# Start-up of the mixer phase: finer waits before the first projections, warm-up matmuls on zeros, and a later place for the edge-term work

A Trainium2 kernel in raw Bass, reviewed for correctness before it was run.

## The reference

~~~python
import numpy as np
import jax
import jax.numpy as jnp
def _softmax(x, axis=-1):
    return jax.nn.softmax(x, axis=axis)
def _gelu(x):
    return jax.nn.gelu(x, approximate=True)
def _silu(x):
    return jax.nn.silu(x)
def _sigmoid(x):
    return jax.nn.sigmoid(x)
def _layernorm(x, axis=-1, eps=1e-05):
    m = jnp.mean(x, axis=axis, keepdims=True)
    v = jnp.var(x, axis=axis, keepdims=True)
    return (x - m) / jnp.sqrt(v + eps)
def _scatter_add(tgt, idx, src, axis=0):
    return tgt.at[idx].add(src)
def _segment_sum(src, seg, n):
    return jax.ops.segment_sum(src, seg, n)
kernel_name = 'mk_decoder_postln_d1_seqx_r4_12008f'
def setup_inputs(seed: int=0):
    np.random.seed(seed)
    _w = jnp.asarray
    def _rec_inputs():
        import jax
        import jax.numpy as jnp
        _rk = jax.random.key(seed)
        x = -0.0002928 + 1 * jax.random.normal(jax.random.fold_in(_rk, 1), (16, 256, 256), jnp.float32)
        _lenS = 256 - jax.random.randint(jax.random.fold_in(_rk, 7), (16,), 0, max(1, 256 // 4) + 1, jnp.int32)
        _lenS2 = 256 - jax.random.randint(jax.random.fold_in(_rk, 8), (16,), 0, max(1, 256 // 4) + 1, jnp.int32)
        _ctx_1024P = jax.random.normal(jax.random.fold_in(_rk, 11), (16, 16, 256), jnp.float32)
        _ctx_1024c = jax.random.dirichlet(jax.random.fold_in(_rk, 511), 0.3 * jnp.ones((16,), jnp.float32), (16, 256))
        _ctx_1024t = jnp.einsum('bsk,bkd->bsd', _ctx_1024c, _ctx_1024P)
        _ctx_1024t = _ctx_1024t * jax.lax.rsqrt(jnp.mean(jnp.square(_ctx_1024t)) + 1e-12) * 0.953939
        ctx_1024 = -1.39393e-06 + 0.999914 * (_ctx_1024t + 0.3 * jax.random.normal(jax.random.fold_in(_rk, 611), (16, 256, 256), jnp.float32))
        return (x, ctx_1024)
    x, ctx_1024 = _rec_inputs()
    def _L0_attn_setup():
        import jax, jax.numpy as jnp
        import numpy as np
        B_, S_, IN_, H_, N_, K_ = (8, 512, 256, 512, 32, 4)
        key = jax.random.key(seed)
        ks = jax.random.split(key, 8)
        rn = lambda k, shape, s: jax.random.normal(k, shape, jnp.float32) * s
        return {'x': rn(ks[0], (B_, S_, IN_), 1.0), 'W_in': rn(ks[1], (2 * H_, IN_), 0.02), 'b_in': jnp.zeros((2 * H_,), jnp.float32), 'conv_w': rn(ks[2], (H_, 1, K_), 0.1), 'conv_b': jnp.zeros((H_,), jnp.float32), 'W_ssm': rn(ks[3], (N_, H_), 0.02), 'b_ssm': jnp.zeros((N_,), jnp.float32), 'A': -jnp.eye(N_, dtype=jnp.float32), 'Bv': rn(ks[4], (N_,), 0.01), 'Cv': rn(ks[5], (N_,), 0.01), 'Dv': jnp.ones((H_,), jnp.float32), 'W_out': rn(ks[6], (IN_, H_), 0.02), 'b_out': jnp.zeros((IN_,), jnp.float32)}
    _L0_attn_all = _L0_attn_setup()
    _L0_attn_in = {k: v for k, v in _L0_attn_all.items() if k in ('W_in', 'b_in', 'conv_w', 'conv_b', 'W_ssm', 'b_ssm', 'A', 'Bv', 'Cv', 'Dv', 'W_out', 'b_out')}
    del _L0_attn_all
    def _L0_xattn_setup():
        import jax, jax.numpy as jnp
        import numpy as np
        EMBED_DIM = 256
        NUM_HEADS = 16
        HEAD_DIM = EMBED_DIM // NUM_HEADS
        key = jax.random.key(seed)
        ks = jax.random.split(key, 11)
        B, N, C = (2, 512, EMBED_DIM)
        s = 1.0 / np.sqrt(C)
        return {'query': jax.random.normal(ks[0], (B, N, C), jnp.float32), 'key': jax.random.normal(ks[1], (B, N, C), jnp.float32), 'value': jax.random.normal(ks[2], (B, N, C), jnp.float32), 'Wq': jax.random.normal(ks[3], (C, C), jnp.float32) * s, 'bq': jnp.zeros((C,), jnp.float32), 'Wk': jax.random.normal(ks[4], (C, C), jnp.float32) * s, 'bk': jnp.zeros((C,), jnp.float32), 'Wv': jax.random.normal(ks[5], (C, C), jnp.float32) * s, 'bv': jnp.zeros((C,), jnp.float32), 'Wo': jax.random.normal(ks[6], (C, C), jnp.float32) * s, 'bo': jnp.zeros((C,), jnp.float32)}
    _L0_xattn_all = _L0_xattn_setup()
    _L0_xattn_in = {k: v for k, v in _L0_xattn_all.items() if k in ('Wq', 'bq', 'Wk', 'bk', 'Wv', 'bv', 'Wo', 'bo')}
    del _L0_xattn_all
    def _L0_ffn_setup():
        import jax, jax.numpy as jnp
        import numpy as np
        N_EXPERTS = 8
        CAP_FACTOR = 1.25
        BATCH, SEQ, DMODEL, DFF = (4, 512, 256, 1024)
        key = jax.random.key(seed)
        k0, k1, k2, k3 = jax.random.split(key, 4)
        x = jax.random.normal(k0, (BATCH, SEQ, DMODEL), dtype=jnp.float32)
        Wr = jax.random.normal(k1, (DMODEL, N_EXPERTS), dtype=jnp.float32) * 0.02
        W1 = jax.random.normal(k2, (N_EXPERTS, DMODEL, DFF), dtype=jnp.float32) * 0.02
        W2 = jax.random.normal(k3, (N_EXPERTS, DFF, DMODEL), dtype=jnp.float32) * 0.02
        return {'x': x, 'Wr': Wr, 'W1': W1, 'W2': W2}
    _L0_ffn_all = _L0_ffn_setup()
    _L0_ffn_in = {k: v for k, v in _L0_ffn_all.items() if k in ('Wr', 'W1', 'W2')}
    del _L0_ffn_all
    return {'x': x, 'ctx_1024': ctx_1024, 'L0_attn_W_in': _L0_attn_in['W_in'], 'L0_attn_b_in': _L0_attn_in['b_in'], 'L0_attn_conv_w': _L0_attn_in['conv_w'], 'L0_attn_conv_b': _L0_attn_in['conv_b'], 'L0_attn_W_ssm': _L0_attn_in['W_ssm'], 'L0_attn_b_ssm': _L0_attn_in['b_ssm'], 'L0_attn_A': _L0_attn_in['A'], 'L0_attn_Bv': _L0_attn_in['Bv'], 'L0_attn_Cv': _L0_attn_in['Cv'], 'L0_attn_Dv': _L0_attn_in['Dv'], 'L0_attn_W_out': _L0_attn_in['W_out'], 'L0_attn_b_out': _L0_attn_in['b_out'], 'L0_xattn_Wq': _L0_xattn_in['Wq'], 'L0_xattn_bq': _L0_xattn_in['bq'], 'L0_xattn_Wk': _L0_xattn_in['Wk'], 'L0_xattn_bk': _L0_xattn_in['bk'], 'L0_xattn_Wv': _L0_xattn_in['Wv'], 'L0_xattn_bv': _L0_xattn_in['bv'], 'L0_xattn_Wo': _L0_xattn_in['Wo'], 'L0_xattn_bo': _L0_xattn_in['bo'], 'L0_ffn_Wr': _L0_ffn_in['Wr'], 'L0_ffn_W1': _L0_ffn_in['W1'], 'L0_ffn_W2': _L0_ffn_in['W2']}
def reference(x, ctx_1024, L0_attn_W_in, L0_attn_b_in, L0_attn_conv_w, L0_attn_conv_b, L0_attn_W_ssm, L0_attn_b_ssm, L0_attn_A, L0_attn_Bv, L0_attn_Cv, L0_attn_Dv, L0_attn_W_out, L0_attn_b_out, L0_xattn_Wq, L0_xattn_bq, L0_xattn_Wk, L0_xattn_bk, L0_xattn_Wv, L0_xattn_bv, L0_xattn_Wo, L0_xattn_bo, L0_ffn_Wr, L0_ffn_W1, L0_ffn_W2):
    import jax
    import jax.numpy as jnp
    def _L0_attn_ref(x, W_in, b_in, conv_w, conv_b, W_ssm, b_ssm, A, Bv, Cv, Dv, W_out, b_out):
        import jax, jax.numpy as jnp
        import numpy as np
        B_, S_, IN_, H_, N_, K_ = (8, 512, 256, 512, 32, 4)
        resid = x
        xz = x @ W_in.T + b_in
        xh, gate = jnp.split(xz, 2, axis=-1)
        K = conv_w.shape[-1]
        xc = jnp.transpose(xh, (0, 2, 1))
        xc = jax.lax.conv_general_dilated(xc, conv_w, window_strides=(1,), padding=[(K - 1, 0)], dimension_numbers=('NCH', 'OIH', 'NCH'), feature_group_count=xc.shape[1])
        xc = xc + conv_b[None, :, None]
        xh = jax.nn.silu(jnp.transpose(xc, (0, 2, 1)))
        x_ssm = xh @ W_ssm.T + b_ssm
        def step(h, u):
            h = h @ A.T + u * Bv
            return (h, h @ Cv)
        h0 = jnp.zeros((x.shape[0], A.shape[0]), x.dtype)
        _, s = jax.lax.scan(step, h0, jnp.swapaxes(x_ssm, 0, 1))
        s = jnp.swapaxes(s, 0, 1)
        ssm_out = s[..., None] * xh + Dv * xh
        y = ssm_out * jax.nn.silu(gate)
        y = y @ W_out.T + b_out
        return y + resid
    def _L0_xattn_ref(query, key, value, Wq, bq, Wk, bk, Wv, bv, Wo, bo):
        import jax, jax.numpy as jnp
        import numpy as np
        EMBED_DIM = 256
        NUM_HEADS = 16
        HEAD_DIM = EMBED_DIM // NUM_HEADS
        B, N, C = query.shape
        H, D = (NUM_HEADS, HEAD_DIM)
        q = query @ Wq.T + bq
        k = key @ Wk.T + bk
        v = value @ Wv.T + bv
        q = q.reshape(B, N, H, D).transpose(0, 2, 1, 3)
        k = k.reshape(B, N, H, D).transpose(0, 2, 1, 3)
        v = v.reshape(B, N, H, D).transpose(0, 2, 1, 3)
        scores = jnp.einsum('bhqd,bhkd->bhqk', q, k) / jnp.sqrt(jnp.asarray(D, q.dtype))
        attn = jax.nn.softmax(scores, axis=-1)
        out = jnp.einsum('bhqk,bhkd->bhqd', attn, v)
        out = out.transpose(0, 2, 1, 3).reshape(B, N, C)
        return out @ Wo.T + bo
    def _L0_ffn_ref(x, Wr, W1, W2):
        import jax, jax.numpy as jnp
        import numpy as np
        N_EXPERTS = 8
        CAP_FACTOR = 1.25
        BATCH, SEQ, DMODEL, DFF = (4, 512, 256, 1024)
        B, S, D = x.shape
        E = W1.shape[0]
        cap = int(CAP_FACTOR * B * S / E)
        t = x.reshape(-1, D)
        probs = jax.nn.softmax(t @ Wr, axis=-1)
        idx = jnp.argmax(probs, axis=-1)
        pmax = jnp.max(probs, axis=-1)
        onehot = jax.nn.one_hot(idx, E, dtype=jnp.int32)
        pos = jnp.sum(jnp.cumsum(onehot, axis=0) * onehot, axis=-1) - 1
        kept = pos < cap
        flat = idx * cap + jnp.minimum(pos, cap - 1)
        disp = jnp.zeros((E * cap, D), t.dtype).at[flat].add(t * kept[:, None].astype(t.dtype))
        ein = disp.reshape(E, cap, D)
        h = jax.nn.relu(jnp.einsum('ecd,edf->ecf', ein, W1))
        eout = jnp.einsum('ecf,efd->ecd', h, W2).reshape(E * cap, D)
        comb = jnp.where(kept[:, None], eout[flat], t)
        factor = jnp.where(kept, pmax, jnp.ones_like(pmax))
        out = (comb * factor[:, None]).reshape(B, S, D)
        return out
    x = _layernorm(x + _L0_attn_ref(x, L0_attn_W_in, L0_attn_b_in, L0_attn_conv_w, L0_attn_conv_b, L0_attn_W_ssm, L0_attn_b_ssm, L0_attn_A, L0_attn_Bv, L0_attn_Cv, L0_attn_Dv, L0_attn_W_out, L0_attn_b_out), axis=-1)
    x = _layernorm(x + _L0_xattn_ref(x, ctx_1024, ctx_1024, L0_xattn_Wq, L0_xattn_bq, L0_xattn_Wk, L0_xattn_bk, L0_xattn_Wv, L0_xattn_bv, L0_xattn_Wo, L0_xattn_bo), axis=-1)
    x = _layernorm(x + _L0_ffn_ref(x, L0_ffn_Wr, L0_ffn_W1, L0_ffn_W2), axis=-1)
    return x
_drawn_inputs = setup_inputs
def setup_inputs(seed=0):
    import zlib
    import numpy as np
    out = dict(_drawn_inputs(seed))
    spreads = {'L0_attn_b_in': (0.0, 0.1),
     'L0_attn_conv_b': (0.0, 0.1),
     'L0_attn_b_ssm': (0.0, 0.1),
     'L0_attn_Dv': (1.0, 0.2),
     'L0_attn_b_out': (0.0, 0.1),
     'L0_xattn_bq': (0.0, 0.1),
     'L0_xattn_bk': (0.0, 0.1),
     'L0_xattn_bv': (0.0, 0.1),
     'L0_xattn_bo': (0.0, 0.1)}
    factors = {}
    for name, (base, spread) in spreads.items():
        noise = np.random.default_rng([zlib.crc32(name.encode()), seed]).standard_normal(out[name].shape)
        drawn = base * np.exp(spread * noise) if base else spread * noise
        out[name] = jnp.asarray(drawn.astype(out[name].dtype))
    for name, factor in factors.items():
        out[name] = (out[name] * factor).astype(out[name].dtype)
    return out
~~~

## The kernel before

This version passed the check below.

Parts that the change does not touch are left out, as marked.

~~~python
from contextlib import ExitStack
import concourse.bass as bass
from concourse import mybir
F32 = mybir.dt.float32
F32R = mybir.dt.float32r
BF16 = mybir.dt.bfloat16
I32 = mybir.dt.int32
U32 = mybir.dt.uint32
ALU = mybir.AluOpType
ACT = mybir.ActivationFunctionType
AX = mybir.AxisListType
P = 128
B, S, D = 16, 256, 256
H, NS, K = 512, 32, 4
NH, HD = 16, 16
E, CAP, F = 8, 640, 1024
NT = B * S
KD = D // P
MH = H // P
EPS = 1e-5
G = 2
NG = B // G
GT = G * S
L = 16
NC = S // L
Q4 = L // 4
FAR = float(1 << 20)
ROW = D + 2
# ... lines 29 to 41 left out
def mixer_in(nc, T, PS, sem, c, dram):
    gated = c["gated"]
    HI, LO = 0, 1
    PARTS = ((HI, HI), (HI, LO), (LO, HI))
# ... lines 46 to 53 left out
    x_raw = T("x_raw", [P, 2, KD, GT], F32)
    xt = [T("x_hi", [P, 2, KD, GT], F32R), T("x_lo", [P, 2, KD, GT], F32R)]
    conv = T("conv", [P, 3, G, S], F32)
    xh = T("xh", [P, 2, MH, GT], F32)
# ... lines 58 to 66 left out
    w_loc = T("w_loc", [P, Q4, NS], F32)
    w_lag = T("w_lag", [P, 4, 4, NS], F32)
    ends = T("ends", [P, 4, B], F32)
    s_all = T("s_all", [P, 4, B], F32)
    ps_xh = PS("ps_xh", [P, 4, 512], F32)
    ps_gate = PS("ps_gate", [P, 2, 512], F32)
    ps_u = PS("ps_u", [P, 512], F32)
    ps_set = PS("ps_set", [P, 512], F32)
    w_here, x_here, a_here = sem("w_here"), [sem("x_even"), sem("x_odd")], sem("a_here")
    b_here, w_hi, w_lo, x_hi, x_lo = sem("b_here"), sem("w_hi"), sem("w_lo"), sem("x_hi"), sem("x_lo")
    xh_mm, gate_mm, u_mm = sem("xh_mm"), sem("gate_mm"), sem("u_mm")
    init_ready, conv_ready, xh_ready = sem("init_ready"), sem("conv_ready"), sem("xh_ready")
    gate_ready, gated_done, u_ready = sem("gate_ready"), sem("gated_done"), sem("u_ready")
    conv_step, edge_step = sem("conv_step"), sem("edge_step")
    pow_mm, pow_copied, tables, zeroed = sem("pow_mm"), sem("pow_copied"), sem("tables"), sem("zeroed")
    end_mm, ends_ready, s_mm, s_ready = sem("end_mm"), sem("ends_ready"), sem("s_mm"), sem("s_ready")
    st_mm, st_ready = sem("st_mm"), sem("st_ready")
    LEVELS = 8
    LEVEL_AT = {(level // 2, 2 * (level % 2)): level for level in range(LEVELS)}
    def powers(level):
        n = 1 << level
        turned = 3 * NS if level < 4 else P
        return (ps_set[:, 0:n], ps_set[:, P:P + n * NS] if level < 4 else None, ps_set[0:NS, 3 * P:4 * P],
                ps_set[0:NS, turned:turned + NS])
    with nc.Block() as block:
        @block.sync
        def _(sp):
            def load_x(g):
                need(sp, x_lo, g - 1)
                sp.dma_start(x_raw[:, g % 2], dram["x_t"][:, g * GT:(g + 1) * GT].rearrange("(k p) t -> p k t", p=P)
                             ).then_inc(x_here[g % 2], 16)
            load_x(0)
            sp.dma_start(w_raw[:], dram["w_in"].rearrange("(k p) (a m n) -> p k a m n", p=P, a=2, m=MH)
                         ).then_inc(w_here, 16)
            sp.dma_start(bias_in[:], dram["b_in"]).then_inc(b_here, 16)
            sp.dma_start(bias_cv[:], dram["conv_b"]).then_inc(b_here, 16)
            sp.dma_start(taps[:], dram["conv_w"]).then_inc(b_here, 16)
            sp.dma_start(a_rep[:, 0, :], dram["a_rep"]).then_inc(a_here, 16)
            sp.dma_start(a_tr[:, 0, :], dram["a_tr"]).then_inc(a_here, 16)
            sp.dma_start(cw[:, 0:1], dram["c_rep"]).then_inc(a_here, 16)
            sp.dma_start(pw[:, 0, :], dram["eye_rep"]).then_inc(a_here, 16)
            sp.dma_start(b_col[:], dram["b_rep"]).then_inc(a_here, 16)
            sp.dma_start(w_ssm[:], dram["w_ssm"].rearrange("(k p) n -> p k n", p=P)).then_inc(a_here, 16)
            sp.dma_start(bias_ssm[:], dram["b_ssm"]).then_inc(a_here, 16)
            for g in range(1, NG):
                load_x(g)
            for tile, source in c["loads"]:
                sp.dma_start(tile, source).then_inc(c["loaded"], 16)
            sp.wait_ge(c["blank_ready"], 2)
            sp.dma_start(dram["rows"].rearrange("(t p) r -> p t r", p=P),
                         c["blank"][:, None, :].to_broadcast([P, E * CAP // P, ROW])).then_inc(c["rows_blank"], 16)
            sp.wait_ge(st_ready, 1)
            for cq in range(4):
                sp.dma_start(dram["scan"].rearrange("b (q c i) -> q b c i", q=4, c=4)[cq],
                             c["s_rows"][B * cq:B * (cq + 1), :].rearrange("p (c n) -> p c n", c=4)[:, :, 0:L]
                             ).then_inc(c["scan_out"], 16)
        @block.gpsimd
        def _(pool):
            nc.gpsimd.memset(c["blank"][:, 0:D], 0.0).then_inc(c["blank_ready"], 1)
            nc.gpsimd.memset(c["blank"][:, D:ROW], FAR).then_inc(c["blank_ready"], 1)
            for g in range(NG):
                for m in range(MH):
                    pool.wait_ge(xh_ready, MH * g + m + 1)
                    pool.wait_ge(gate_ready, MH * g + m + 1)
                    nc.gpsimd.tensor_tensor(gated[:, m, g * GT:(g + 1) * GT], xh[:, g % 2, m, :], sgate[:, m, :],
                                            ALU.mult).then_inc(gated_done, 1)
        @block.tensor
        def _(pe):
            def project(out, half, g, m):
                for n, (a, b) in enumerate(PARTS):
                    for k in range(KD):
                        mm = pe.matmul(out, w_in[a][:, k, half, m, :], xt[b][:, g % 2, k, :],
                                       start=(n == 0 and k == 0), stop=(n == 2 and k == KD - 1))
                return mm
            def inject(g):
                need(pe, u_ready, g)
                pe.wait_ge(xh_ready, MH * (g + 1))
                for m in range(MH):
                    quarters = xh[:, g % 2, m, :].rearrange("p (c r q) -> p r c q", r=4, q=Q4)
                    for r in range(4):
                        mm = pe.matmul(ps_u[NS * r:NS * (r + 1), 0:GT // 4], w_ssm[:, m, 0:NS], quarters[:, r],
                                       start=(m == 0), stop=(m == MH - 1), skip_group_check=True)
                mm.then_inc(u_mm, 1)
            def square(level):
                n, cur, mats = 1 << level, level % 2, level < 4
                p_c, p_p, p_a, p_t = powers(level)
                if level == 0:
                    pe.wait_ge(a_here, 7 * 16)
                else:
                    pe.wait_ge(pow_copied, level)
                pe.matmul(p_c, a_rep[:, cur, :], cw[0:NS, 0:n], start=True, stop=True, skip_group_check=True)
                if mats:
                    pe.matmul(p_p, a_rep[:, cur, :], pw[0:NS, 0:n, :].rearrange("p k n -> p (k n)"),
                              start=True, stop=True, skip_group_check=True)
                pe.matmul(p_a, a_tr[:, cur, :], a_rep[:, cur, :], start=True, stop=True, skip_group_check=True)
                pe.matmul(p_t, a_rep[:, cur, 0:NS], a_tr[:, cur, :], start=True, stop=True,
                          skip_group_check=True).then_inc(pow_mm, 1)
            for g in range(NG):
                pe.wait_ge(x_lo, g + 1)
                for m in range(MH):
                    i = MH * g + m
                    if g == 0:
                        pe.wait_ge(w_lo, m + 1)
                    need(pe, gate_ready, i - 1)
                    project(ps_gate[:, i % 2, :], 1, g, m).then_inc(gate_mm, 1)
                    need(pe, conv_ready, i - 3)
                    project(ps_xh[:, i % 4, :], 0, g, m).then_inc(xh_mm, 1)
                    if (g, m) in LEVEL_AT:
                        square(LEVEL_AT[g, m])
                    if m == 1 and g > 0:
                        inject(g - 1)
            inject(NG - 1)
            pe.wait_ge(u_ready, NG)
            pe.wait_ge(tables, 1)
            for q in range(Q4):
                mm = pe.matmul(ps_set[:, 0:NC * B], w_end[:, q].rearrange("p r n -> p (r n)"),
                               u[:, q].rearrange("p c b -> p (c b)"), start=(q == 0), stop=(q == Q4 - 1))
            mm.then_inc(end_mm, 1)
            uc = u[:].rearrange("p q (cq c4) b -> p q c4 cq b", c4=4)
            for c4 in range(4):
                for q in range(Q4):
                    pe.matmul(ps_xh[NS * c4:NS * (c4 + 1), 0, 0:4 * B], w_loc[:, q, :], uc[:, q, c4],
                              start=(q == 0), stop=False, skip_group_check=True)
            pe.wait_ge(ends_ready, 1)
            for lag in range(4):
                mm = pe.matmul(ps_xh[:, 0, lag * B:4 * B], w_lag[:, lag].rearrange("p c n -> p (c n)"),
                               ends[:, 0:4 - lag, :].rearrange("p c b -> p (c b)"),
                               start=False, stop=(lag == 3), skip_group_check=True)
            mm.then_inc(s_mm, 1)
            pe.wait_ge(s_ready, 1)
            pe.wait_ge(gate_ready, MH * NG)
            pe.wait_ge(c["loaded"], 16 * len(c["loads"]))
            pe.transpose(ps_gate[0:4 * B, 0, 0:P], s_all[:].rearrange("p c b -> p (c b)"), c["eye"][:]
                         ).then_inc(st_mm, 1)
        @block.scalar
        def _(act):
            def split_w(m):
                nc.scalar.copy(w_in[HI][:, :, :, m, :], w_raw[:, :, :, m, :]).then_inc(w_hi, 1)
            def split_x(g):
                act.wait_ge(x_here[g % 2], 16 * (g // 2 + 1))
                need(act, xh_mm, MH * (g - 1))
                nc.scalar.copy(xt[HI][:, g % 2], x_raw[:, g % 2]).then_inc(x_hi, 1)
            def xh_of(i):
                g, m = i // MH, i % MH
                act.wait_ge(conv_ready, i + 1)
                need(act, gated_done, MH * (g - 2) + m + 1)
                need(act, u_mm, g - 1)
                nc.scalar.activation(xh[:, g % 2, m, :], conv[:, i % 3].rearrange("p b t -> p (b t)"), ACT.Silu
                                     ).then_inc(xh_ready, 1)
            def inject_out(g):
                act.wait_ge(u_mm, g + 1)
                nc.scalar.activation(u[:, :, :, g * G:(g + 1) * G],
                                     ps_u[:, 0:GT // 4].rearrange("p (b c q) -> p q c b", b=G, c=NC, q=Q4), ACT.Identity,
                                     bias=bias_ssm[:]).then_inc(u_ready, 1)
            split_x(0)
            act.wait_ge(w_here, 16)
            for m in range(MH):
                split_w(m)
            act.wait_ge(edge_step, 8)
            for g in range(NG):
                for m in range(MH):
                    i = MH * g + m
                    act.wait_ge(gate_mm, i + 1)
                    need(act, gated_done, i - MH + 1)
                    nc.scalar.activation(sgate[:, m, :], ps_gate[:, i % 2, :], ACT.Silu,
                                         bias=bias_in[:, MH + m:MH + m + 1]).then_inc(gate_ready, 1)
                    act.wait_ge(xh_mm, i + 1)
                    need(act, xh_ready, i - 2)
                    nc.scalar.activation(conv[:, i % 3].rearrange("p b t -> p (b t)"), ps_xh[:, i % 4, :], ACT.Identity,
                                         bias=edge[:, m, K - 1:K], scale=taps[:, m, K - 1:K]).then_inc(init_ready, 1)
                    if i:
                        xh_of(i - 1)
                    if m == 1 and g + 1 < NG:
                        split_x(g + 1)
                    if m == 2 and g > 0:
                        inject_out(g - 1)
            xh_of(MH * NG - 1)
            inject_out(NG - 1)
        @block.vector
        def _(dve):
            def split_x(g):
                dve.wait_ge(x_hi, g + 1)
                need(dve, xh_mm, MH * (g - 1))
                nc.vector.tensor_tensor(xt[LO][:, g % 2], x_raw[:, g % 2], xt[HI][:, g % 2].bitcast(F32), ALU.subtract
                                        ).then_inc(x_lo, 1)
            def edges():
                st = Steps(dve, edge_step, 8, 0)
                dve.wait_ge(b_here, 48)
                b = bias_in[:, 0:MH]
                st.done(nc.vector.tensor_tensor(edge[:, :, 2], taps[:, :, 0], b, ALU.mult))
                for k in (1, 2, 3):
                    st.done(nc.vector.tensor_tensor(edge[:, :, (2 - k) % K], taps[:, :, k], b, ALU.mult))
                    st.done(nc.vector.tensor_tensor(edge[:, :, (2 - k) % K], edge[:, :, (2 - k) % K],
                                                    edge[:, :, 3 - k], ALU.add))
                st.done(nc.vector.tensor_tensor(edge[:, :, K - 1], edge[:, :, K - 1], bias_cv[:], ALU.add))
                st.end()
            def power_out(level):
                n, nxt = 1 << level, (level + 1) % 2
                p_c, p_p, p_a, p_t = powers(level)
                dve.wait_ge(pow_mm, level + 1)
                last = nc.vector.tensor_copy(cw[:, n:2 * n], p_c)
                if level < 4:
                    last = nc.vector.tensor_copy(pw[:, n:2 * n, :].rearrange("p k n -> p (k n)"), p_p)
                if level < LEVELS - 1:
                    nc.vector.tensor_copy(a_rep[:, nxt, :], p_a)
                    last = nc.vector.tensor_copy(a_tr[:, nxt, :], p_t)
                last.then_inc(pow_copied, 1)
            def scan_tables():
                dve.wait_ge(pow_copied, LEVELS)
                dve.wait_ge(zeroed, 2)
                nc.vector.tensor_scalar(gw[:], cw[:, 0:L], b_col[:, 0:1], None, ALU.mult).then_inc(zeroed, 1)
                dve.wait_ge(zeroed, 3)
                for r in range(4):
                    rows = slice(NS * r, NS * (r + 1))
                    for q in range(Q4):
                        i = Q4 * r + q
                        nc.vector.tensor_scalar(w_end[rows, q], pw[rows, L - 1 - i:L - i, :].to_broadcast([NS, 4, NS]),
                                                b_col[rows, 0:1], None, ALU.mult)
                        nc.vector.tensor_copy(w_loc[rows, q, i:L], gw[rows, 0:L - i])
                    lags = w_lag[rows].rearrange("p a b n -> p (a b) n")
                    last = nc.vector.tensor_copy(lags[:, r + 1:, 0:L],
                                                 cw[rows, 1:1 + L * (L - 1 - r)].rearrange("p (l i) -> p l i", i=L))
                last.then_inc(tables, 1)
            def convolve(i):
                m, out = i % MH, conv[:, i % 3]
                ps = ps_xh[:, i % 4, :].rearrange("p (b t) -> p b t", b=G)
                dve.wait_ge(init_ready, i + 1)
                st = Steps(dve, conv_step, K - 1, i)
                st.done(nc.vector.tensor_tensor(out[:, :, 0:K - 1], out[:, :, 0:K - 1],
                                                edge[:, m:m + 1, 0:K - 1].to_broadcast([P, G, K - 1]), ALU.subtract))
                for k in range(K - 2, -1, -1):
                    late = K - 1 - k
                    op = nc.vector.scalar_tensor_tensor(out[:, :, late:S], ps[:, :, 0:S - late], taps[:, m, k:k + 1],
                                                        out[:, :, late:S], ALU.mult, ALU.add)
                    if k:
                        st.done(op)
                op.then_inc(conv_ready, 1)
            nc.vector.memset(w_loc[:], 0.0).then_inc(zeroed, 1)
            nc.vector.memset(w_lag[:], 0.0).then_inc(zeroed, 1)
            edges()
            split_x(0)
            for m in range(MH):
                dve.wait_ge(w_hi, m + 1)
                nc.vector.tensor_tensor(w_in[LO][:, :, :, m, :], w_raw[:, :, :, m, :],
                                        w_in[HI][:, :, :, m, :].bitcast(F32), ALU.subtract).then_inc(w_lo, 1)
            for g in range(NG):
                for m in range(MH):
                    convolve(MH * g + m)
                    if (g, m) in LEVEL_AT:
                        power_out(LEVEL_AT[g, m])
                    if m == 1 and g + 1 < NG:
                        split_x(g + 1)
                if g == LEVELS // 2:
                    scan_tables()
            dve.wait_ge(end_mm, 1)
            for c4 in range(4):
                rows = slice(NS * c4, NS * (c4 + 1))
                last = nc.vector.tensor_copy(ends[rows], ps_set[rows, 0:NC * B].rearrange(
                    "p (cq c4 b) -> p c4 cq b", c4=4, b=B)[:, c4])
            last.then_inc(ends_ready, 1)
            dve.wait_ge(s_mm, 1)
            nc.vector.tensor_copy(s_all[:], ps_xh[:, 0, 0:4 * B].rearrange("p (c b) -> p c b", b=B)).then_inc(s_ready, 1)
            dve.wait_ge(st_mm, 1)
            nc.vector.tensor_copy(c["s_rows"][:], ps_gate[0:4 * B, 0, 0:P]).then_inc(st_ready, 1)
            dve.wait_ge(st_ready, 1)
            dve.wait_ge(gated_done, MH * NG)
def attend(nc, T, PS, sem, c, dram):
    gated = c["gated"]
    w, eye, ones = c["w"], c["eye"], c["ones"]
    KT = S // P
    MR = 3 * HD
    NP = NH // 2
    SIDES = (0, P // 2)
    HH = NH // 2
    VW = 2 * HD
    AL, WL = 4, 5
    PV = 4
    NG4 = NH // PV
    SCALE = HD ** -0.5
    xres = T("xres", [P, KT, D], F32)
    ctx = T("ctx", [P, 2, KD, S], F32)
    sb = T("sb", [P, 2, S], F32)
    y = T("y", [P, MH, S], F32)
    r1 = T("r1", [P, KT, D], F32)
    x1 = T("x1", [P, KT, D], F32)
    x1t = T("x1t", [P, KD, S], F32)
    kq = T("kq", [P, KD, S], F32)
    half = T("half", [P, 2, KD, S], F32R)
    qst = T("qst", [P, 2, NP, S], F32R)
    kst = T("kst", [P, 2, NP, S], F32R)
    vals = T("vals", [P, 2, KT, NH, VW], F32)
    nmax = T("nmax", [P, 2, KT, 2, NP], F32)
    mrow = T("mrow", [NH, S], F32R)
    pt = T("pt", [P, 4, 2, KT, S], F32)
    oraw = T("oraw", [P, 4, S], F32)
    rec = T("rec", [P, NH], F32)
    onrm = T("onrm", [P, KT, D], F32)
    ont = T("ont", [P, KD, S], F32)
    x2t = T("x2t", [P, KD, S], F32)
    pay = T("pay", [P, 2, KT, ROW], F32)
    st1, mv1, ve1 = T("st1", [P, KT, 6], F32), T("mv1", [P, KT, 2], F32), T("ve1", [P, KT], F32)
    st2, mv2, ve2 = T("st2", [P, KT, 6], F32), T("mv2", [P, KT, 2], F32), T("ve2", [P, KT], F32)
    st3, mv3, ve3 = T("st3", [P, KT, 6], F32), T("mv3", [P, KT, 2], F32), T("ve3", [P, KT], F32)
    power = T("power", [P, KT], F32)
# ... lines 371 to 397 left out
    KIN, QIN = 4 * 16, 4 * 16
    k_st, q_st = [s["k_st0"], s["k_st1"]], [s["q_st0"], s["q_st1"]]
    FIRST, LAST = 6, B - 3
# ... lines 401 to 410 left out
    def use(j, per, parity):
        if isinstance(j, int):
            return (j // 2 + 1) * per
        return j * (per // 2) + (per if parity == 0 else per // 2)
    def settled(eng):
        eng.wait_ge(s["setup_pe"], 1)
    def behind(n, h, slots):
        return (n - 2, h - slots, 2) if h >= slots else (n - 3, h - slots + NH, 3)
    with nc.Block() as block:
        @block.sync
        def _(sp):
# ... lines 422 to 456 left out
            def store(j, p, which, split, stored):
                sp.wait_ge(split, j + 1)
                for m in range(KD):
                    sp.dma_start(hscr[p, which, m].rearrange("(c d) h t -> (d h) c t", c=2),
                                 half[:, :, m, :].bitcast(F32)).then_inc(stored[m], 16)
            sp.wait_ge(c["scan_out"], 64)
            load_s(0, 0)
# ... lines 464 to 510 left out
        def _(pool):
# ... lines 512 to 524 left out
            def split_lo(j, hi, done):
                pool.wait_ge(hi, j + 1)
                nc.gpsimd.tensor_tensor(half[:, 1], kq[:], half[:, 0].bitcast(F32), ALU.subtract).then_inc(done, 1)
            residual(0, 0)
            def step(n, p):
# ... lines 530 to 572 left out
        def _(pe):
# ... lines 574 to 579 left out
            def keys(j, p, m):
# ... lines 581 to 583 left out
                for k in range(KD):
                    mm = pe.matmul(ps_d[:, m * S:(m + 1) * S], w["k"][:, k, m * P:(m + 1) * P], ctx[:, p, k, :],
                                   start=(k == 0), stop=(k == KD - 1), skip_group_check=True)
                if m == KD - 1:
                    mm.then_inc(s["k_mm"], 1)
            def values(j, p, t, dense):
                if t == 0 and dense is not None:
                    pe.wait_ge(s["q_out"], dense + 1)
                for k in range(KD):
                    mm = pe.matmul(ps_d[:, t * D:(t + 1) * D], ctx[:, p, k, t * P:(t + 1) * P], w["v"][:, k, :],
                                   start=(k == 0), stop=(k == KD - 1), skip_group_check=True)
                if t == KT - 1:
                    mm.then_inc(s["v_mm"], 1)
            def mixer_out(j, t):
# ... lines 598 to 601 left out
                for m in range(MH):
                    mm = pe.matmul(ps_d[:, t * D:(t + 1) * D], y[:, m, t * P:(t + 1) * P], w["out"][:, m, :],
                                   start=(m == 0), stop=(m == MH - 1), skip_group_check=True)
                if t == KT - 1:
                    mm.then_inc(s["wout_mm"], 1)
# ... lines 607 to 611 left out
            def queries(j, m):
                if m == 0:
                    pe.wait_ge(s["x1t_out"], j + 1)
                for k in range(KD):
                    mm = pe.matmul(ps_d[:, m * S:(m + 1) * S], w["q"][:, k, m * P:(m + 1) * P], x1t[:, k, :],
                                   start=(k == 0), stop=(k == KD - 1), skip_group_check=True)
                if m == KD - 1:
                    mm.then_inc(s["q_mm"], 1)
# ... lines 620 to 625 left out
            def scores(j, p, k):
# ... lines 627 to 630 left out
                for t in range(KT):
                    for side, base in enumerate(SIDES):
                        mm = pe.matmul(ps_m[:, side, t, :], qst[base:base + MR, p, k, t * P:(t + 1) * P],
                                       kst[base:base + MR, p, k, :], start=True, stop=True, skip_group_check=True)
                mm.then_inc(s["max_mm"], 1)
            def scores_t(j, p, k):
# ... lines 637 to 639 left out
                for t in range(KT):
                    for side, base in enumerate(SIDES):
                        mm = pe.matmul(ps_a[:, side, t, :], kst[base:base + MR + 1, p, k, t * P:(t + 1) * P],
                                       qst[base:base + MR + 1, p, k, :], start=True, stop=True, skip_group_check=True)
                mm.then_inc(s["att_mm"], 1)
            def weigh(j, p, g):
# ... lines 646 to 651 left out
                for t in range(KT):
                    for i in range(PV):
                        h = PV * g + i
                        mm = pe.matmul(ps_o[VW * i:VW * (i + 1), g, :], vals[:, p, t, h, :],
                                       pt[:, h // 2 % 4, h % 2, t, :],
                                       start=(t == 0), stop=(t == KT - 1), skip_group_check=True)
                mm.then_inc(s["pv_mm"], 1)
            def sums_by_query(j, t):
                if t == 0:
                    pe.wait_ge(s["oraw_hi"], j + 1)
                    need(pe, s["place_done"], j)
                else:
                    pe.wait_ge(s["on_done"], 2 * j + 1)
                for g in range(4):
                    mm = pe.transpose(ps_e[:, g * P:(g + 1) * P], oraw[:, g, t * P:(t + 1) * P], eye[:])
                mm.then_inc(s["ot_mm"], 1)
            def project_out(j, t):
                if t == 0:
                    pe.wait_ge(s["ont_out"], j + 1)
                for k in range(KD):
                    mm = pe.matmul(ps_e[:, t * D:(t + 1) * D], ont[:, k, t * P:(t + 1) * P], w["o"][:, k, :],
                                   start=(k == 0), stop=(k == KD - 1), skip_group_check=True)
                if t == KT - 1:
                    mm.then_inc(s["oproj_mm"], 1)
            def router(j):
                pe.wait_ge(s["x2t_out"], j + 1)
                for t in range(KT):
                    for k in range(KD):
                        mm = pe.matmul(ps_e[:, t * E:(t + 1) * E], x2t[:, k, t * P:(t + 1) * P], w["r"][:, k, :],
                                       start=(k == 0), stop=(k == KD - 1), skip_group_check=True)
                mm.then_inc(s["logit_mm"], 1)
            def count(j):
                pe.wait_ge(s["hot_ready"], j + 1)
                need(pe, s["carry_ready"], j)
                for t in range(KT):
                    here = ps_e[:, t * E:(t + 1) * E]
                    pe.matmul(here, tri[:], hot[:, t, :], start=True, stop=False, skip_group_check=True)
                    if t:
                        pe.matmul(here, ones_b[:], hot[:, 0, :], start=False, stop=False, skip_group_check=True)
                    mm = pe.matmul(here, ones_b[:], carry[:], start=False, stop=True, skip_group_check=True)
                mm.then_inc(s["cum_mm"], 1)
            def step(n, p):
                q = 1 - p
                for h in range(NH):
# ... lines 696 to 698 left out
                    if head % 2 == 0 and on(n, lag):
                        scores_t(j, p if lag == 2 else q, head // 2)
                    if h == 0 and on(n, 2):
                        maxima_rows(n - 2, p)
                    j, head, lag = behind(n, h, WL)
                    if head % PV == PV - 1 and on(n, lag):
                        weigh(j, p if lag == 2 else q, head // PV)
                    if h == 1 and on(n, 0):
                        keys(n, p, 1)
# ... lines 708 to 725 left out
                    if h in (8, 9) and on(n, 1):
                        values(n - 1, q, h - 8, n if on(n, 0) else None)
                    if h == 12 and on(n, 3):
                        pe.wait_ge(s["on_done"], 2 * (n - 3) + 2)
# ... lines 730 to 739 left out
        def _(act):
# ... lines 741 to 746 left out
            def split_hi(j, out, hi, stored, before):
                act.wait_ge(out, j + 1)
                need(act, stored[0], before)
                need(act, stored[1], before)
                nc.scalar.copy(half[:, 0], kq[:]).then_inc(hi, 1)
            def sums_out(j, half_of, done):
                act.wait_ge(s["pv_mm"], NG4 * j + NG4 // 2 * (half_of + 1))
# ... lines 754 to 817 left out
        def _(dve):
# ... lines 819 to 840 left out
            def step(n, p):
# ... lines 842 to 846 left out
                for h in range(NH):
                    if h % 2 == 0 and on(n, 1):
                        dve.wait_ge(s["max_mm"], NP * (n - 1) + h // 2 + 1)
                        nc.vector.tensor_reduce(nmax[:, q, :, :, h // 2].rearrange("p t s -> p s t"), ps_m[:], AX.X, ALU.max,
                                                negate=True).then_inc(s["max_done"], 1)
                    if h == 1 and on(n, 4):
                        dve.wait_ge(s["rstd2"], i + 1)
# ... lines 854 to 954 left out
def experts(nc, T, PS, sem, c, dram):
    eye = c["eye"]
    TS = CAP // P
    FT = F // P
    HC = CAP // 2
    HI, LO = 0, 1
    PARTS = ((HI, HI), (HI, LO), (LO, HI))
# ... lines 962 to 981 left out
    TURNS = (TS + 1) // 2
    TURN_AT = {FT - 1 - TURNS + i: i for i in range(TURNS)}
    def use(e, per, parity):
        if isinstance(e, int):
            return (e // 2 + 1) * per
        return e * (per // 2) + (per if parity == 0 else per // 2)
    def run(eng, step):
        step(0, 0)
# ... lines 990 to 993 left out
        step(E - 2, 0)
        step(E - 1, 1, last=True)
    def flat(x):
        return x.rearrange("p a b -> p (a b)")
    with nc.Block() as block:
# ... lines 999 to 1020 left out
        def _(pe):
            def turn_rows(e, p, i):
                if isinstance(e, int) and e == 0:
                    pe.wait_ge(c["rows_first"][i], 16)
                elif i == 0:
                    pe.wait_ge(rows_in[p], use(e, 16, p) - (16 if p == 0 else 0))
                need(pe, s["turn_lo"], e * TURNS + i - 1)
                for t in range(2 * i, min(2 * i + 2, TS)):
# ... lines 1029 to 1046 left out
            def down(e, p):
                pe.wait_ge(s["w2_lo"], e + 1)
                for t in range(TS):
                    need(pe, s["res_done"], e * TS + t - 1)
                    for f in range(FT):
                        if t == 0:
                            pe.wait_ge(s["hid_hi"], e * FT + f + 1)
                        pe.matmul(ps_y[:, (p + t) % 2, 0:2 * D], hid[:, HI, f, t * P:(t + 1) * P],
                                  w2[:, p, f].rearrange("p a d -> p (a d)"), start=(f == 0), stop=False,
                                  skip_group_check=True)
                    if t == 0:
                        pe.wait_ge(s["hid_lo"], (e + 1) * FT)
                    for f in range(FT):
                        mm = pe.matmul(ps_y[:, (p + t) % 2, 0:D], hid[:, LO, f, t * P:(t + 1) * P], w2[:, p, f, HI],
                                       start=False, stop=(f == FT - 1), skip_group_check=True)
                    mm.then_inc(s["out_mm"], 1)
            for i in range(TURNS):
# ... lines 1064 to 1074 left out
        def _(act):
            def x_hi(e, p, i):
                act.wait_ge(s["turn_mm"], e * TURNS + i + 1)
                need(act, s["hid_mm"], (e - 1) * FT)
# ... lines 1079 to 1089 left out
            for i in range(TURNS):
                x_hi(0, 0, i)
            w2_hi(0, 0)
            def step(e, p, last=False):
                for f in range(FT):
# ... lines 1095 to 1098 left out
                    if f in TURN_AT and not last:
                        x_hi(e + 1, 1 - p, TURN_AT[f])
                if not last:
                    w1_hi(e + 1, 1 - p)
# ... lines 1103 to 1105 left out
        def _(dve):
            def x_lo(e, p, i):
                dve.wait_ge(s["turn_hi"], e * TURNS + i + 1)
                src, dst = turned(e, p, i)
# ... lines 1110 to 1132 left out
            for i in range(TURNS):
                x_lo(0, 0, i)
            def step(e, p, last=False):
                before = not isinstance(e, int) or e > 0
                for f in range(FT):
# ... lines 1138 to 1146 left out
                    if f in TURN_AT and not last:
                        x_lo(e + 1, 1 - p, TURN_AT[f])
                for t in range(TS):
                    dve.wait_ge(s["out_mm"], e * TS + t + 1)
# ... lines 1151 to 1194 left out
def decoder(nc, dram):
    with ExitStack() as whole:
        def keep(name, shape, dt):
            return whole.enter_context(nc.sbuf_tensor(name, shape, dt))
        def sem(name):
            return whole.enter_context(nc.semaphore(name))
        dram["rows"] = nc.dram_tensor("rows_dram", (E * CAP, ROW), F32, kind="Internal").ap()
# ... lines 1202 to 1209 left out
        with ExitStack() as first_two:
            def hold(name, shape, dt=F32):
                return first_two.enter_context(nc.sbuf_tensor(name, shape, dt))
            def load(name, shape, pattern=None, **kw):
                tile = hold(name + "_sb", shape)
                source = dram[name] if pattern is None else dram[name].rearrange(pattern, **kw)
                c["loads"].append((tile[:], source))
                return tile
            c["s_rows"] = hold("s_rows", [4 * B, P])
            dram["scan"] = nc.dram_tensor("scan_dram", (B, S), F32, kind="Internal").ap()
            c["blank"] = hold("blank", [P, ROW])
            c["hscr"] = nc.dram_tensor("halves_dram", (2, 2, KD, 2 * HD, P // HD, S), F32, kind="Internal").ap()
# ... lines 1222 to 1231 left out
            for part, before in ((mixer_in, {}), (attend, {"x2b": [P, S // P, D], "r2": [P, S // P, D],
                                                          "twice": [P, 2, S // P, D]})):
                with ExitStack() as own:
                    def tile(name, shape, dt):
                        return own.enter_context(nc.sbuf_tensor(name, shape, dt))
                    def bank(name, shape, dt):
                        return own.enter_context(nc.psum_tensor(name, shape, dt))
                    def flag(name):
                        return own.enter_context(nc.semaphore(name))
# ... lines 1241 to 1243 left out
        with ExitStack() as own:
            def tile(name, shape, dt):
                return own.enter_context(nc.sbuf_tensor(name, shape, dt))
            def bank(name, shape, dt):
                return own.enter_context(nc.psum_tensor(name, shape, dt))
            def flag(name):
                return own.enter_context(nc.semaphore(name))
            experts(nc, tile, bank, flag, c, dram)
def laid_out(inputs):
# ... lines 1253 to 1260 left out
    arrays = {
# ... lines 1262 to 1264 left out
        "w_ssm": np.tile(a(mix + "W_ssm").T, (1, 4)), "b_ssm": np.tile(a(mix + "b_ssm"), 4)[:, None],
        "a_rep": np.tile(a(mix + "A"), (1, 4)), "a_tr": a(mix + "A").T,
        "c_rep": np.tile(a(mix + "Cv"), 4)[:, None], "b_rep": np.tile(a(mix + "Bv"), 4)[:, None],
# ... lines 1268 to 1278 left out
    arrays["eye_rep"] = np.tile(np.eye(NS, dtype=one), (4, 1))
# ... lines 1280 to 1282 left out
    arrays["kinds"] = np.tile(np.arange(E, dtype=one), (P, 1))
    arrays["tokens"] = np.arange(NT, dtype=one).reshape(NT // P, P).T
    return {n: np.ascontiguousarray(v) for n, v in arrays.items()}
def kernel(**inputs):
# ... lines 1287 to 1292 left out
    for name, v in laid_out(inputs).items():
        arrays["in_" + name] = v
        dram[name] = nc.dram_tensor("in_" + name, v.shape, _mybir.dt.from_np(v.dtype), kind="ExternalInput").ap()
    dram["out"] = nc.dram_tensor("out_rows", (NT, D), _mybir.dt.from_np(_np.dtype("float32")), kind="ExternalOutput").ap()
# ... lines 1297 to 1300 left out
~~~

## The change

The change shortens the time before TensorE does useful work in `mixer_in`. In the first group, each of the three hi/lo product terms of the gate projection waits only for the operand halves it reads. Ten matmuls on a zeroed table keep the array busy while the loads and splits run. VectorE splits x and the weights before it computes the convolution edge terms, and ScalarE waits for those terms only where the first convolution start value needs them.

~~~diff
--- before.py
+++ after.py
@@ -133,8 +133,16 @@
         @block.tensor
         def _(pe):
             def project(out, half, g, m):
                 for n, (a, b) in enumerate(PARTS):
+                    if g == 0 and half == 1:
+                        if n == 0:
+                            pe.wait_ge(x_hi, 1)
+                            pe.wait_ge(w_hi, m + 1)
+                        elif n == 1:
+                            pe.wait_ge(x_lo, 1)
+                        else:
+                            pe.wait_ge(w_lo, m + 1)
                     for k in range(KD):
                         mm = pe.matmul(out, w_in[a][:, k, half, m, :], xt[b][:, g % 2, k, :],
                                        start=(n == 0 and k == 0), stop=(n == 2 and k == KD - 1))
                 return mm
@@ -160,14 +168,16 @@
                               start=True, stop=True, skip_group_check=True)
                 pe.matmul(p_a, a_tr[:, cur, :], a_rep[:, cur, :], start=True, stop=True, skip_group_check=True)
                 pe.matmul(p_t, a_rep[:, cur, 0:NS], a_tr[:, cur, :], start=True, stop=True,
                           skip_group_check=True).then_inc(pow_mm, 1)
+            pe.wait_ge(zeroed, 2)
+            still = w_lag[:, 0].rearrange("p b n -> p (b n)")
+            for _ in range(10):
+                pe.matmul(ps_set[:, 0:P], still, still, start=True, stop=True, skip_group_check=True)
             for g in range(NG):
-                pe.wait_ge(x_lo, g + 1)
+                need(pe, x_lo, g + 1 if g else 0)
                 for m in range(MH):
                     i = MH * g + m
-                    if g == 0:
-                        pe.wait_ge(w_lo, m + 1)
                     need(pe, gate_ready, i - 1)
                     project(ps_gate[:, i % 2, :], 1, g, m).then_inc(gate_mm, 1)
                     need(pe, conv_ready, i - 3)
                     project(ps_xh[:, i % 4, :], 0, g, m).then_inc(xh_mm, 1)
@@ -221,9 +231,8 @@
             split_x(0)
             act.wait_ge(w_here, 16)
             for m in range(MH):
                 split_w(m)
-            act.wait_ge(edge_step, 8)
             for g in range(NG):
                 for m in range(MH):
                     i = MH * g + m
                     act.wait_ge(gate_mm, i + 1)
@@ -231,8 +240,10 @@
                     nc.scalar.activation(sgate[:, m, :], ps_gate[:, i % 2, :], ACT.Silu,
                                          bias=bias_in[:, MH + m:MH + m + 1]).then_inc(gate_ready, 1)
                     act.wait_ge(xh_mm, i + 1)
                     need(act, xh_ready, i - 2)
+                    if i == 0:
+                        act.wait_ge(edge_step, 8)
                     nc.scalar.activation(conv[:, i % 3].rearrange("p b t -> p (b t)"), ps_xh[:, i % 4, :], ACT.Identity,
                                          bias=edge[:, m, K - 1:K], scale=taps[:, m, K - 1:K]).then_inc(init_ready, 1)
                     if i:
                         xh_of(i - 1)
@@ -302,14 +313,14 @@
                         st.done(op)
                 op.then_inc(conv_ready, 1)
             nc.vector.memset(w_loc[:], 0.0).then_inc(zeroed, 1)
             nc.vector.memset(w_lag[:], 0.0).then_inc(zeroed, 1)
-            edges()
             split_x(0)
             for m in range(MH):
                 dve.wait_ge(w_hi, m + 1)
                 nc.vector.tensor_tensor(w_in[LO][:, :, :, m, :], w_raw[:, :, :, m, :],
                                         w_in[HI][:, :, :, m, :].bitcast(F32), ALU.subtract).then_inc(w_lo, 1)
+            edges()
             for g in range(NG):
                 for m in range(MH):
                     convolve(MH * g + m)
                     if (g, m) in LEVEL_AT:
~~~

## The check

The check is the build for the chip, then a run in the instruction-level simulator with its race detector on. The run must end, and the outputs must be finite and agree with the reference within bounds. The ways it can end:

A. it passes
B. a data race: two accesses to the same memory (SBUF, PSUM or DRAM) that nothing orders, a PSUM bank conflict among them
C. a semaphore race: a wait that different increments can meet, or an increment or clear that is not ordered with a wait and can change what the wait sees
D. deadlock or hang: instructions wait on each other for ever, whether the build finds the cycle, the simulator stops, or the run times out
E. NaN or inf turns up in an output or on the way
F. wrong values: finite, but they differ from the reference by more than the check allows
G. a read of memory that was never written or still holds another tile's data, or an access out of bounds
H. the build refuses the kernel: no space, an operand or instruction that the hardware rules do not allow, or a check of the builder such as low-precision accumulation
I. the chip stops the program with an error

## The review, before the run

**`bias_in`, highest risk.** SP writes it with `sp.dma_start(bias_in[:], dram["b_in"]).then_inc(b_here, 16)`. The only wait on `b_here` is `dve.wait_ge(b_here, 48)` inside `edges()`.

ScalarE reads the tile twice over: through `edge`, and directly in the gate activation with `bias=bias_in[:, MH + m:MH + m + 1]`. Before the change, `act.wait_ge(edge_step, 8)` stood ahead of the whole loop. It therefore covered the direct read too, by way of VectorE's wait on `b_here`.

Now that wait sits after the gate activation of i = 0. What precedes that activation on ScalarE is:
- `x_here[0]` ≥ 16 and `w_here` ≥ 16;
- `gate_mm` ≥ 1;
- `need(act, gated_done, -3)`, which is empty.

`gate_mm` = 1 carries `zeroed` ≥ 2, `x_hi` ≥ 1, `w_hi` ≥ 1, `x_lo` ≥ 1 and `w_lo` ≥ 1. On VectorE the two memsets, `split_x(0)` and the `w_lo` subtractions now all come before `edges()`, so none of these implies `b_here`.

The x and w loads are issued before the bias load, so even first-in-first-out completion would not help. The Trainium skill's DMA page adds that only the full completion semaphore shows that data has landed. The DMA write of `bias_in` and ScalarE's read at i = 0 are unordered. From i = 1 on, the `edge_step` wait has passed and the read is safe.

By timing the small bias load probably lands first. It follows the 1 MiB weight load, and ScalarE still has four `split_w` copies of 512 elements per partition to do, about 2.5 µs. The values would then be right and no unwritten read would show. A detector that works from ordering still reports the pair.

**`edge` and `taps`.** `edge_step` counts 1 + 3·2 + 1 = 8, and ScalarE waits for 8 before the first read of either. VectorE runs `edges()` before `convolve(0)`. Safe.

**Projection waits.** `PARTS` is (HI,HI), (HI,LO), (LO,HI). The first term waits for `x_hi` and `w_hi`, the second for `x_lo`, the third for `w_lo`. These match the operands read. The half-0 projection for the same m follows in PE order, and each split covers both halves of column block m. For g ≥ 1, `need(pe, x_lo, g + 1 ...)` is as before.

**Warm-up matmuls.** `pe.wait_ge(zeroed, 2)` needs both memsets, so `w_lag` is written. `still` is [128,128] and the output is 128 fp32 columns in one bank. `square` later overwrites parts of `ps_set` with `start=True` on the same engine. No other engine touches that bank before `pow_mm`.

`scan_tables` rewrites `w_lag` only after `pow_copied` reaches 8. Those increments follow VectorE's waits on `pow_mm`, which follow the warm-up in PE order. That write-after-read is closed.

**Semaphores.** The third `zeroed` increment comes after `pow_copied` = 8, hence after PE's wait. The repeated waits on `x_hi` and `x_lo` for 1 are met by the first increment of one engine. No counts changed.

**Deadlock.** ScalarE's splits depend on DMAs only. VectorE's splits depend on ScalarE's, and `edges()` depends on `b_here`. PE's i = 0 projections need only the splits. ScalarE's later `edge_step` wait needs only VectorE. There is no cycle.

**PSUM and numerics.** The gate bank's reuse by parity is still guarded by `gate_ready` ≥ i − 1, and the xh banks by `conv_ready` ≥ i − 3. The order of the product terms is unchanged, and so is the arithmetic.

The place that deserves the least trust is the first `sgate` activation and its `bias_in` operand.

Chances: A 7%, B 86%, C 1%, D 1%, E 1%, F 1%, G 2%, H 1%, I 0%.

Forecast: B.

## The result

The version failed with a data race.

~~~text
RaceCondition: Single-core race (core 0)
READ(bias_in) without proper synchronization with prior op WRITE(bias_in) that updates b_here to 16, but this READ only waited on b_here >= 0. The prior op is SDMA packets on HWDGE queue of SP (qSPDynamicHW) engines 0,1,2,3,4,5,6,7,8,9,10,11,12,13,14,15 (#2 on engine 0).
Prior Instruction I-54 :  SP DMACopy out=[dt.float32@bias_in_set:[[8, 128], [1, 8]]] in=[dt.float32@in_b_in_set:[[8, 128], [1, 8]]] queue=qSPDynamicHW mode=Copy oob_is_err=True cce_op=AluOpType.bypass single_packet=False ant_dge_precooked=True  update:S[b_here]+=16
Current Instruction I-899 : ACT Activation wait:S[gate_mm]>=1 out=[dt.float32@sgate_set:[[2048, 128], [1, 512]]] in=[dt.float32@ps_gate_set:[[1024, 128], [1, 512]], dt.float32@bias_in_set+4:[[8, 128], [1, 1]], 1, 0] func=ActivationFunctionType.Silu  update:S[gate_ready]++1
~~~

## The repair

A later version passed the same check. Against the failing version:

~~~diff
--- before.py
+++ after.py
@@ -226,18 +226,19 @@
             def inject_out(g):
                 act.wait_ge(u_mm, g + 1)
                 nc.scalar.activation(u[:, :, :, g * G:(g + 1) * G],
                                      ps_u[:, 0:GT // 4].rearrange("p (b c q) -> p q c b", b=G, c=NC, q=Q4), ACT.Identity,
                                      bias=bias_ssm[:]).then_inc(u_ready, 1)
             split_x(0)
             act.wait_ge(w_here, 16)
             for m in range(MH):
                 split_w(m)
+            act.wait_ge(b_here, 48)
             for g in range(NG):
                 for m in range(MH):
                     i = MH * g + m
                     act.wait_ge(gate_mm, i + 1)
                     need(act, gated_done, i - MH + 1)
                     nc.scalar.activation(sgate[:, m, :], ps_gate[:, i % 2, :], ACT.Silu,
                                          bias=bias_in[:, MH + m:MH + m + 1]).then_inc(gate_ready, 1)
                     act.wait_ge(xh_mm, i + 1)
                     need(act, xh_ready, i - 2)
~~~

## Why

**The fault.** SP fills the tile with `sp.dma_start(bias_in[:], dram["b_in"]).then_inc(b_here, 16)`. ScalarE reads it directly in every gate activation, with `bias=bias_in[:, MH + m:MH + m + 1]`. In the code shown, the only wait on that semaphore is `dve.wait_ge(b_here, 48)` inside `edges()`, on VectorE.

Before the change, ScalarE was covered at second hand. `act.wait_ge(edge_step, 8)` stood ahead of the loop. VectorE's eighth `edge_step` increment comes after its own wait for 48, so that one line ordered the reads of `edge` and `taps`, and also the direct read of `bias_in`.

The change placed the line for `edge` and `taps` alone. It moved it under `if i == 0:`, just ahead of the `conv` activation that reads `edge`. The gate activation of the same trip stands earlier in the loop body and lost its cover.

The same edit took away the other possible path. `edges()` moved behind `split_x(0)` and the `w_lo` subtractions. So `gate_mm` ≥ 1, which carries `x_hi`, `x_lo`, `w_hi` and `w_lo` through PE's new waits, says nothing about `b_here`.

The message agrees line by line:
- The reader is an ACT Activation with `wait:S[gate_mm]>=1`. The code waits for `i + 1`, so this is i = 0.
- Its bias operand is `bias_in_set+4`. MH is 512 / 128 = 4, so `MH + m` is 4 at m = 0.
- The writer is the DMA that takes `b_here` to 16, the first of three on that semaphore.
- "this READ only waited on b_here >= 0" means that no chain of waits reaching ScalarE includes `b_here`.

Only the trip i = 0 is exposed. From i = 1 on, ScalarE has passed the `edge_step` wait.

**The repair.** It is one line, `act.wait_ge(b_here, 48)`, between the `split_w` loop and the group loop. Three DMAs add 16 each to `b_here`, so 48 is reached only when all three have landed. The number matters. The three are in flight on one semaphore, and the Trainium skill's "DMA: Bandwidth & Descriptors" warns that a partial count on a shared semaphore can be filled by a later transfer's engines. A wait for 16 would therefore not prove that `bias_in` has arrived.

This cures the fault rather than silencing the check, because ScalarE now waits for the write itself. It keeps what the change was after: ScalarE's splits still run before the wait, and ScalarE does not wait for the edge arithmetic until the first `conv` activation. The `edge_step` wait stays necessary, since `edge` is written by VectorE.

The repair touches nothing else. The split waits in `project`, the ten warm-up matmuls on `still` and the later `edges()` all remain in the version that passed, so none of them had to be undone.

**Not settled.** The run stopped at the ordering violation, so it does not show whether the read would have returned old data. No timing of either version is shown, so the gain from the change is unknown.

## On a chip

The hazard is real on a chip: nothing in the code makes ScalarE wait for the bias DMA before its first gate activation, and the Trainium skill's "Trainium Architecture — The Big Picture" says engines synchronise only through semaphores. A late load would give the first 128 gate channels of the first two sequences a wrong bias, with no error raised. By the order of work the small load probably lands in time, but no chip run is shown.

## The review in hindsight

The review was right, and it named the exact access the tool reported: the i = 0 gate activation reading `bias_in`. The deciding step was to ask what the moved `act.wait_ge(edge_step, 8)` had protected besides `edge`. It then listed the waits ahead of the first gate activation and found that "none of these implies `b_here`".

It also separated likely timing from ordering. It estimated that the small load would probably land first and still forecast a race rather than wrong values or an unwritten read. Its other findings, on the warm-up matmuls, the per-term waits, the semaphore counts and the absence of a cycle, agree with the repaired version, which passed with all of those lines in place.

## What to carry to other kernels

When a wait is moved later or made narrower, list every access between its old place and its new one, and for each operand name the wait that still orders it. A wait on a compute engine's result often also covers a DMA that the engine waited for; a direct reader of that DMA's tile needs its own wait, or another chain of waits that reaches it, once the cover moves. When several DMAs are in flight together on one semaphore, wait for their full total. A load that should finish early is still unordered until a wait says so.
